# A change to a kernel

A Trainium2 kernel in raw Bass for eight cores. Each change is traced through the code before it is run; then its result is given, and at the end why.

## The inputs

From the reference program:

~~~python
kernel_name = 'mk_seq_preln_d1_jaxref_4096_05d227'
def setup_inputs(seed: int = 0):
    np.random.seed(seed)
    _w = jnp.asarray
    def _L0_attn_setup():
        import jax, jax.numpy as jnp
        import numpy as np
        DIM = 4096
        N_HEADS = 32
        HEAD_DIM = DIM // N_HEADS
        key = jax.random.key(seed)
        k0, k1, k2, k3, k4 = jax.random.split(key, 5)
        B, T = (2, 2048)
        x = jax.random.normal(k0, (B, T, DIM), dtype=jnp.float32)
        s = 1.0 / np.sqrt(DIM)
        wq = jax.random.normal(k1, (DIM, DIM), dtype=jnp.float32) * s
        wk = jax.random.normal(k2, (DIM, HEAD_DIM), dtype=jnp.float32) * s
        wv = jax.random.normal(k3, (DIM, HEAD_DIM), dtype=jnp.float32) * s
        wo = jax.random.normal(k4, (DIM, DIM), dtype=jnp.float32) * s
        return {'x': x, 'wq': wq, 'wk': wk, 'wv': wv, 'wo': wo}
    _L0_attn_in = _L0_attn_setup()
    def _L0_ffn_setup():
        import jax, jax.numpy as jnp
        import numpy as np
        B, S, D, O, E, R = (2, 4096, 4096, 4096, 8, 16)
        TOP_K = 2
        SCALING = 32.0 / 16.0
        key = jax.random.key(seed)
        k = jax.random.split(key, 6)
        x = jax.random.normal(k[0], (B, S, D), dtype=jnp.float32)
        W_base = jax.random.normal(k[1], (O, D), dtype=jnp.float32) * 0.02
        b_base = jax.random.normal(k[2], (O,), dtype=jnp.float32) * 0.02
        W_router = jax.random.normal(k[3], (E, D), dtype=jnp.float32) * 0.01
        lora_A = jax.random.normal(k[4], (E, R, D), dtype=jnp.float32) * (1.0 / np.sqrt(D))
        lora_B = jax.random.normal(k[5], (E, O, R), dtype=jnp.float32) * 0.02
        return {'x': x, 'W_base': W_base, 'b_base': b_base, 'W_router': W_router, 'lora_A': lora_A, 'lora_B': lora_B}
    _L0_ffn_in = _L0_ffn_setup()
    _d = {
        "L0_attn_x": _L0_attn_in["x"],
        "L0_attn_wq": _L0_attn_in["wq"],
        "L0_attn_wk": _L0_attn_in["wk"],
        "L0_attn_wv": _L0_attn_in["wv"],
        "L0_attn_wo": _L0_attn_in["wo"],
        "L0_ffn_W_base": _L0_ffn_in["W_base"],
        "L0_ffn_b_base": _L0_ffn_in["b_base"],
        "L0_ffn_W_router": _L0_ffn_in["W_router"],
        "L0_ffn_lora_A": _L0_ffn_in["lora_A"],
        "L0_ffn_lora_B": _L0_ffn_in["lora_B"],
    }
    _x0 = _d["L0_attn_x"]
    _d["L0_attn_x"] = jax.random.normal(jax.random.fold_in(jax.random.key(seed), 1), (1, 8192, 4096), dtype=_x0.dtype)
    del _x0
    return _d
~~~

## The kernel

This version passes the check below. Parts that the changes do not touch are left out, as marked.

~~~python
import contextlib
import numpy as np
import ml_dtypes
import concourse.bass as bass
import concourse.mybir as mybir
from concourse.bass_utils import run_bass_kernel_spmd
from concourse.alu_op_type import AluOpType as OP
F32 = mybir.dt.float32
BF16 = mybir.dt.bfloat16
AF = mybir.ActivationFunctionType
bf = ml_dtypes.bfloat16
D = 4096
# ... lines 13 to 15 left out
NEARLY = 8
NENT = 64
SCALE = 1.0 / float(np.sqrt(128.0))
# ... lines 19 to 26 left out
         + [(s, tt) for half in (LOW, HIGH) for s in (6, 7) for tt in half]
         + [(s, tt) for half in (LOW, HIGH) for s in (8, 9, 10) for tt in half]
         + [(s, tt) for s in range(11, 16) for tt in range(8)])
UNIT_OF = {u: n for n, u in enumerate(UNITS)}
FINAL_UNIT = [max(n for n, u in enumerate(UNITS) if u[0] == s) for s in range(16)]
QUARTER_UNIT = [UNIT_OF[(7, 3)] - 1 + (10 * k) // 16 for k in range(16)] + [
    UNIT_OF[(8, 0)] + (3 * k) // 4 for k in range(16)]
QUARTERS_AT = {n: [k for k in range(32) if QUARTER_UNIT[k] == n] for n in QUARTER_UNIT}
ROUTER_AT = {QUARTER_UNIT[4 * tt + 3] + 1: tt for tt in range(8)}
EXPERT_AT = {QUARTER_UNIT[4 * tt + 3] + 2: tt for tt in range(8)}
def n_batches(e):
    return e // 2 + 1
FIRST_BATCH = [sum(n_batches(x) for x in range(e)) for e in range(NENT + 1)]
NBATCH = FIRST_BATCH[NENT]
# ... lines 41 to 46 stand in the diff
        p -= NU
    return AT_POS.get(p)
def sums_of(e):
    n, first = (e + 1) // 4, FIRST_BATCH[e]
    parts = max(1, (n + 3) // 4)
    out = []
    for i in range(parts):
        size = n // parts + (i < n % parts)
        rest = (e + 1) % 4 if i == parts - 1 else 0
        out.append((e, first, size, rest >= 2, rest % 2 == 1))
        first += 2 * size
    return out
SUMS = [x for e in range(NENT) for x in sums_of(e)]
SUMS_BY = [sum(1 for x in SUMS if x[0] < e) for e in range(NENT + 1)]
def last_batch(k):
    e, first, size, pair, single = SUMS[k]
    return first + 2 * size + pair + single - 1
STEPS = [(k, i) for k in range(len(SUMS)) for i in range(1, max(SUMS[k][2], 1) + 1)]
def is_end(n):
    k, i = STEPS[n]
    return i == max(SUMS[k][2], 1)
END_STEP = {STEPS[n][0]: n for n in range(len(STEPS)) if is_end(n)}
STEP_OF = {}
for n, (k, i) in enumerate(STEPS):
    first = SUMS[k][1]
    reads = range(first + 2 * i if i > 1 else first, first + 2 * i + 2)
    for b in (range(first, last_batch(k) + 1) if is_end(n) else reads):
        STEP_OF.setdefault(b, n)
def sum_ticks():
    add, den, inv = [], [], []
    for n, (k, i) in enumerate(STEPS):
        e, first = SUMS[k][0], SUMS[k][1]
        if not is_end(n):
            add.append(first + 2 * i + 1)
            continue
        a = max(last_batch(k), den[SUMS[k - NRED][0]] if k >= NRED else 0)
        add.append(a)
        if k == SUMS_BY[e + 1] - 1:
            d = max(a + (6 if e >= 12 else 4), den[-1] + 1 if e else 0)
            den.append(d)
            inv.append((d, d + 1) if e >= 12 else (d, d))
    for b in range(NBATCH):
        old = before_in_slot(b)
        assert old is None or add[STEP_OF[old]] < b
    assert add == sorted(add)
    return add, den, inv
NRED = 4
ADD_TICK, DEN_TICK, INV_TICK = sum_ticks()
# ... lines 95 to 101 stand in the diff
        if b + 1 == FIRST_BATCH[e + 1]:
            copy.append(max(pv[b] - (e >= 12), INV_TICK[e - 1][1] if e else 0))
    assert all(pv[b] <= b + NU - 1 for b in range(NBATCH))
    return pv, copy
PV_TICK, COPY_TICK = weighted_ticks()
LAST_TICK = max(PV_TICK[-1], INV_TICK[-1][1], COPY_TICK[-1])
NBUF = 3
def buffer_uses():
    uses = []
    for tick in range(LAST_TICK + 1):
        if tick < NBATCH:
            uses.append(("scores", tick))
        uses += [("den", e) for e in range(NENT - 1) if DEN_TICK[e] == tick]
    buf = {u: n % NBUF for n, u in enumerate(uses)}
    before = {u: uses[n - NBUF] for n, u in enumerate(uses) if n >= NBUF}
    buf["den", NENT - 1] = 2
    before["den", NENT - 1] = [u for u in uses if buf[u] == 2][-1]
# ... lines 119 to 129 left out
def late_tick(tick):
    return NEARLY + (tick - WINDOW_0) // WINDOW, (tick - WINDOW_0) % WINDOW
HALVES = [(0, 0), (1, 0), (0, 1), (1, 1)] + [(ot, hh) for ot in range(2, 32) for hh in range(2)]
LAST_HALF = {ot: i for i, (ot, hh) in enumerate(HALVES)}
EARLY_QUARTER = {2 + (29 * j) // 16: j for j in range(4 * NEARLY)}
# ... lines 135 to 144 left out
        assert {u for u in at[:8 * k + 8] if u is not None} == set(range(8 * k + i + 1))
    return at
def build_nc():
    nc = bass.Bass("TRN2", target_bir_lowering=False)
    xown = nc.dram_tensor("xown", [1024, D], F32, kind="ExternalInput").ap()
    xt = nc.dram_tensor("xt", [NGROUP, 128, NCHUNK * 512], F32, kind="ExternalInput").ap()
    wqh = nc.dram_tensor("wqh", [32, 128, D], F32, kind="ExternalInput").ap()
    wkvh = nc.dram_tensor("wkvh", [128, NCHUNK * 256], F32, kind="ExternalInput").ap()
    woh = nc.dram_tensor("woh", [8, 128, NCHUNK * 512], F32, kind="ExternalInput").ap()
    wbh = nc.dram_tensor("wbh", [8, 128, NCHUNK * 512], F32, kind="ExternalInput").ap()
    bbase = nc.dram_tensor("bbase", [1, D], F32, kind="ExternalInput").ap()
    wra_in = nc.dram_tensor("wra", [128, NCHUNK * 136], F32, kind="ExternalInput").ap()
    bflat = nc.dram_tensor("bflat", [128, D], F32, kind="ExternalInput").ap()
# ... lines 158 to 163 stand in the diff
    held = contextlib.ExitStack()
    def left(stack, name, shape, dtype):
        return stack.enter_context(nc.sbuf_tensor(name, shape, dtype, side="left"))
    def right(stack, name, shape, dtype):
        return stack.enter_context(nc.sbuf_tensor(name, shape, dtype, side="right"))
    with held:
        ident = left(held, "identsb", [128, 128], BF16)
        masks = left(held, "masks", [128, 1024], BF16)
        accs = masks[:].bitcast(F32)
        diagneg, padneg = masks[:, 0:512], masks[:, 512:1024]
        ones = left(held, "ones", [128, 128], BF16)
        eps_t = left(held, "epst", [128, 1], F32)
        shift = left(held, "shift", [128, 1], F32)
        negS = left(held, "negS", [128, 2], F32)
        stats = left(held, "stats", [128, 48], F32)
        mvo = left(held, "mvo", [128, 16], F32)
        negmuo = left(held, "negmuo", [128, 8], F32)
        lnvo = left(held, "lnvo", [128, 8], F32)
        rstdo = left(held, "rstdo", [128, 8], F32)
        negmuro = left(held, "negmuro", [128, 8], F32)
        xnT = left(held, "xnT", [128, NCHUNK * 1024], BF16)
        KV = left(held, "KV", [128, 16384], BF16)
        qr = left(held, "qr", [128, 9 * 4096], BF16)
        pk = contextlib.ExitStack()
        kwork = right(pk, "kwork", [128, 5120], BF16)
        tsum = kwork[:, 0:2048]
        sqf, accx = kwork[:, 0:1024].bitcast(F32), kwork[:, 1024:2048].bitcast(F32)
# ... lines 191 to 196 stand in the diff
        xe1 = right(p2, "xe1", [128, 4096], BF16)
        p2.close()
        p3 = contextlib.ExitStack()
        uring = right(p3, "uring", [128, NU * 1024], BF16)
        red = [right(p3, f"red{i}", [128, 512], BF16) for i in range(NRED)]
        sinv = right(p3, "sinv", [128, 512], F32)
        praw = right(p3, "praw", [128, 512], F32)
        inv16 = right(p3, "inv16", [128, 16], F32)
        p3.close()
        pk.close()
        p4 = contextlib.ExitStack()
        xres = [right(p4, f"xres{i}", [128, 512], F32) for i in range(2)]
        xsum = [right(p4, f"xsum{i}", [128, 512], F32) for i in range(2)]
        x2q = [right(p4, f"x2q{i}", [128, 1024], F32) for i in range(2)]
        xn2q = [right(p4, f"xn2q{i}", [128, 1024], BF16) for i in range(2)]
        biasb = [right(p4, f"biasb{i}", [128, 512], F32) for i in range(2)] + [masks[:].bitcast(F32)]
        wra = right(p4, "wrasb", [128, NCHUNK * 136], BF16)
        h_wT = right(p4, "h_wT", [128, 1024], BF16)
        hw = right(p4, "hw", [128, 128], BF16)
        st2 = right(p4, "st2", [128, 8 * 48], F32)
        mv2 = right(p4, "mvn2", [128, 16], F32)
        negmu2 = right(p4, "negmu2", [128, 8], F32)
        rstd2 = right(p4, "rstdn2", [128, 8], F32)
        negmur2 = right(p4, "negmurn2", [128, 8], F32)
        lnv2 = right(p4, "lnvn2", [128, 8], F32)
        lg = right(p4, "lg", [128, 8], F32)
        m1 = right(p4, "m1", [128, 1], F32)
        negm1 = right(p4, "negm1", [128, 1], F32)
        ee = right(p4, "ee", [128, 8], F32)
        mask1 = right(p4, "mask1", [128, 8], F32)
        lg2 = right(p4, "lg2", [128, 8], F32)
        m2 = right(p4, "m2", [128, 1], F32)
        mask2 = right(p4, "mask2", [128, 8], F32)
        sel2 = right(p4, "sel2", [128, 8], F32)
        es = right(p4, "es", [128, 8], F32)
        ssum5 = right(p4, "ssum5", [128, 1], F32)
        srec = right(p4, "srec", [128, 1], F32)
        ww = right(p4, "ww", [128, 8], F32)
# ... lines 235 to 251 left out
        def u_t(b, n, at=0):
            s = (POS[b] % NU) * 1024 + at * 512
            return uring[:, s:s + n * 512]
# ... lines 255 to 267 left out
        def stat_bank(g):
            return esb if g < NEARLY else kvb
        def k_bank(g):
            return kps[g % 2] if g < NEARLY else kvb
        def v_bank(g):
            return vps[g % 2] if g < NEARLY else kvb
# ... lines 274 to 276 left out
        semstack = contextlib.ExitStack()
        def sem(name):
            return semstack.enter_context(nc.semaphore(f"sem_{name}"))
        with semstack:
            c_setup, g_const = sem("c_setup"), sem("g_const")
            c_xo = [sem(f"c_xo{i}") for i in range(4)]
            d_st, d_ag, d_nm, d_te = (sem(n) for n in ("d_st", "d_ag", "d_nm", "d_te"))
            a_lno, a_rso, a_nro, a_ap, a_te, p_tx = (
                sem(n) for n in ("a_lno", "a_rso", "a_nro", "a_ap", "a_te", "p_tx"))
            c_wkv, c_wkvl, p_S, a_S = sem("c_wkv"), sem("c_wkvl"), sem("p_S"), sem("a_S")
            c_wq = [sem(f"c_wq{i}") for i in range(2)]
            p_q, a_q = sem("p_q"), sem("a_q")
            c_xe = [sem(f"c_xe{i}") for i in range(2)]
# ... lines 290 to 295 stand in the diff
                sem(n) for n in ("p_k", "d_kr", "d_k", "p_v", "d_vr", "d_v", "p_vt", "a_vt"))
            p_sc, a_exp, p_pv, d_pv, d_t, d_red, p_den, d_rec, d_ri, d_rb, d_raw = (
                sem(n) for n in ("p_sc", "a_exp", "p_pv", "d_pv", "d_t", "d_red", "p_den", "d_rec", "d_ri", "d_rb", "d_raw"))
            c_w = [sem(f"c_w{i}") for i in range(3)]
            c_res = [sem(f"c_res{i}") for i in range(2)]
            c_sum = [sem(f"c_sum{i}") for i in range(2)]
            c_x2q = [sem(f"c_x2q{i}") for i in range(2)]
            c_wra, c_lb = sem("c_wra"), sem("c_lb")
            c_bias = [sem(f"c_bias{i}") for i in range(3)]
            p_y, d_y, d_bs, d_xb = sem("p_y"), sem("d_y"), sem("d_bs"), sem("d_xb")
            d_ag2, d_nm2, a_ln2, a_rs2, a_nr2, a_ap2 = (
                sem(n) for n in ("d_ag2", "d_nm2", "a_ln2", "a_rs2", "a_nr2", "a_ap2"))
            p_tx2, d_te2, p_r, a_lgx, d_rt, a_ee, d_hw, p_ht, a_ht = (
                sem(n) for n in ("p_tx2", "d_te2", "p_r", "a_lgx", "d_rt", "a_ee", "d_hw", "p_ht", "a_ht"))
# ... lines 310 to 312 left out
            def after_attention(e):
                e.wait_ge(p_pv, NBATCH)
                e.wait_ge(p_den, NENT)
                e.wait_ge(d_raw, NENT)
# ... lines 317 to 320 left out
            def pe(t):
# ... lines 322 to 340 left out
                def stat_part(g, part, xs):
                    t.wait_ge(d_sq, 8 * (g - NEARLY) + part + 1)
# ... lines 343 to 352 left out
                    if part == 7:
                        t.wait_ge(p_sq, 8 * (g - NEARLY) + 8)
                        t.nop().then_inc(p_st, 1)
                def mean(g):
                    if g >= NEARLY:
                        t.wait_ge(a_st, g - NEARLY + 1)
                        if g == NEARLY:
# ... lines 360 to 368 left out
                def mean_square(g):
                    if g >= NEARLY:
# ... lines 371 to 383 left out
                def early_quarter(j):
# ... lines 385 to 395 left out
                    if q == 3:
                        k.then_inc(p_k, 1)
# ... lines 398 to 436 left out
                def late_part(tick):
                    g, o = late_tick(tick)
                    if not NEARLY <= g < NGROUP:
                        return
                    if o in STAT_AT:
                        part = STAT_AT[o]
                        jq = 4 * (g - NEARLY) + part // 2
# ... lines 444 to 451 left out
                    if o in KEY_AT:
# ... lines 453 to 456 left out
                        jq = 4 * (g - NEARLY) + c // 8
                        ins = t.matmul(kvb, wkv_late(c, 0), xl[jq % NL][:, (c % 8) * 512:(c % 8 + 1) * 512],
                                       start=(c == 0), stop=(c == NCHUNK - 1))
                        if c == NCHUNK - 1:
                            ins.then_inc(p_k, 1)
                    if o in VALUE_AT:
# ... lines 463 to 465 left out
                        jq = 4 * (g - NEARLY) + c // 8
# ... lines 467 to 472 left out
                def free_buffer(what, n):
                    old = BEFORE.get((what, n))
                    if old is None:
                        return
                    if old[0] == "scores":
                        t.wait_ge(a_exp, old[1] + 1)
                    else:
                        t.wait_ge(d_rec, old[1] + 1)
                def scores(b):
                    e, tiles = BATCHES[b]
                    if b == 0:
                        t.wait_ge(a_q, 64)
                        t.wait_ge(c_mask, 32)
                    if b == 1:
# ... lines 487 to 499 stand in the diff
                            ins = t.matmul(to, ident[:], m[:], start=False, stop=m is masks[-1])
# ... lines 501 to 518 stand in the diff
                    ins.then_inc(p_den, 1)
                weighed, done = 0, 0
                for b in range(LAST_TICK + 1):
                    if b < NBATCH:
                        scores(b)
                    while weighed < NBATCH and PV_TICK[weighed] <= b:
                        weighted(weighed)
                        weighed += 1
                    while done < NENT - 1 and DEN_TICK[done] <= b:
                        denominators(done)
                        done += 1
                    if b < NBATCH:
                        late_part(b)
                assert weighed == NBATCH and done == NENT - 1
# ... lines 533 to 556 left out
                t.wait_ge(a_exp, NBATCH)
                for n, (s, tt) in enumerate(UNITS):
                    if n == 1:
                        denominators(NENT - 1)
# ... lines 561 to 581 left out
                    ins.then_inc(p_y, 1)
            def act(s):
# ... lines 584 to 601 left out
                    s.wait_ge(p_tx, n + 1)
                    s.copy(xnT3[:, 8 * q:8 * q + 8, tt * 128:(tt + 1) * 128],
                           ptx[n % 4].rearrange("p (c n) -> p c n", c=8)).then_inc(a_te, 1)
                def copy_query(hid):
                    ot, hh = HALVES[hid]
                    s.wait_ge(p_q, hid + 1)
                    s.copy(qr[:, 4096 + hh * 16384:4096 + (hh + 1) * 16384].rearrange(
                               "p (k h r) -> p k h r", k=32, h=32)[:, :, ot, :],
                           qps[hid % 2].rearrange("p (k r) -> p k r", k=32)).then_inc(a_q, 1)
                def early_squares(j, r):
                    if r == 0:
                        s.wait_ge(c_xe[j % 2], 16 * (j // 2 + 1))
                    if 8 * j + r >= 1:
                        s.wait_ge(d_as, 8 * j + r)
# ... lines 616 to 623 stand in the diff
                    s.copy(kB[:], kvb).then_inc(a_mu, 1)
                def inverse_std(g):
                    s.wait_ge(d_var, g + 1)
                    s.activation(kC[:], kC[:], AF.Ln, bias=eps_t[:], scale=1.0).then_inc(a_lnk, 1)
                    s.wait_ge(a_lnk, g + 1)
                    s.activation(kC[:], kC[:], AF.Exp, bias=0.0, scale=-0.5).then_inc(a_rsk, 1)
                def copy_values(g):
                    s.wait_ge(p_vt, g + 1)
                    s.copy(KV[:, 8192 + g * 512:8192 + (g + 1) * 512],
                           kvb.bitcast(BF16)[:, 0:512]).then_inc(a_vt, 1)
                own_norm(0)
                for tt in range(8):
                    if tt + 1 < 8:
                        own_norm(tt + 1)
# ... lines 638 to 648 left out
                        s.wait_ge(p_S, 1)
                        s.activation(negS[:], kvb[:, 0:2], AF.Identity, bias=0.0,
                                     scale=-1.0).then_inc(a_S, 1)
                    j = EARLY_QUARTER.get(hid - 1)
                    if j is not None and j % 4 == 3:
                        copy_mean(j // 4)
                        inverse_std(j // 4)
                    j = EARLY_QUARTER.get(hid - 3)
                    if j is not None and j % 4 == 3:
                        copy_values(j // 4)
                    if now is not None:
                        for r in range(4, 8):
                            early_squares(now, r)
# ... lines 662 to 672 stand in the diff
                    g, o = late_tick(tick)
                    if not NEARLY <= g < NGROUP:
                        return
                    if o == STAT_COPY_AT:
                        copy_stats(g)
                    if o == MEAN_COPY_AT:
                        copy_mean(g)
                    if o == INVERSE_AT:
                        inverse_std(g)
                    if o == VALUE_COPY_AT:
                        copy_values(g)
                for b in range(NBATCH):
                    exponentials(b)
# ... lines 686 to 738 left out
            def dve(v):
                after_setup(v)
                def own_stats(tt):
# ... lines 742 to 750 left out
                    v.tensor_scalar(negmuo[:, tt:tt + 1], mvo[:, 2 * tt:2 * tt + 1], -1.0, None,
                                    OP.mult).then_inc(d_nm, 1)
# ... lines 753 to 757 left out
                def early_sums(j, r):
                    g, q, k = j // 4, j % 4, 8 * j + r
                    x = xe[j % 2][:, r * 512:(r + 1) * 512]
                    first, last = q == 0 and r == 0, q == 3 and r == 7
# ... lines 762 to 767 left out
                    if first:
                        v.tensor_copy(accx, x).then_inc(d_ax, 1)
                    else:
                        v.tensor_tensor(kA if last else accx, accx, x, OP.add).then_inc(d_ax, 1)
# ... lines 772 to 774 left out
                    if first:
                        v.tensor_copy(accs, sqf).then_inc(d_as, 1)
                    else:
                        v.tensor_tensor(kC if last else accs, accs, sqf, OP.add).then_inc(d_as, 1)
                def squares(g, part, xs):
                    if 8 * (g - NEARLY) + part >= 1:
                        v.wait_ge(p_sq, 8 * (g - NEARLY) + part)
                    x = xs[:, (part % 2) * 2048:(part % 2 + 1) * 2048]
                    v.tensor_tensor(sq, x, x, OP.mult).then_inc(d_sq, 1)
                def variance(g):
                    v.wait_ge(a_mu, g + 1)
                    v.wait_ge(p_ex, g + 1)
                    v.tensor_tensor(kC[:], kB[:], kB[:], OP.mult).then_inc(d_mm, 1)
                    v.wait_ge(d_mm, g + 1)
                    v.tensor_tensor(kC[:], stat_bank(g), kC[:], OP.subtract).then_inc(d_var, 1)
                def scaled_mean(g):
# ... lines 791 to 808 stand in the diff
                        v.wait_ge(p_vt, g)
                    v.scalar_tensor_tensor(vT[:], kB[:], negS[:, 1:2], kA[:],
                                           OP.mult, OP.add).then_inc(d_v, 1)
                own_stats(0)
                own_stats(1)
                for tt in range(8):
                    if tt + 2 < 8:
                        own_stats(tt + 2)
                    own_copy(4 * tt + 1)
                    own_copy(4 * tt + 3)
                for hid in range(2, 64):
                    now = EARLY_QUARTER.get(hid)
                    if now is not None:
                        for r in range(4):
                            early_sums(now, r)
                    j = EARLY_QUARTER.get(hid - 1)
                    if j is not None and j % 4 == 3:
                        g = j // 4
                        variance(g)
                        scaled_mean(g)
                        keys(g)
                        values(g)
                    if now is not None:
                        for r in range(4, 8):
                            early_sums(now, r)
                folds = 0
# ... lines 835 to 843 stand in the diff
                    nonlocal folds
# ... lines 845 to 855 stand in the diff
                        x = tsum if size >= 2 else u_t(first, 4)
                        v.tensor_tensor(half, x[:, 0:1024], x[:, 1024:2048], OP.add).then_inc(d_t, 1)
                        folds += 1
                        v.wait_ge(d_t, folds)
                    if size and pair:
                        v.tensor_tensor(half, half, u_t(rest, 2), OP.add).then_inc(d_t, 1)
                        folds += 1
                        v.wait_ge(d_t, folds)
                    if not size and not pair:
                        v.tensor_copy(to, u_t(rest, 1)).then_inc(d_red, 1)
                    elif not single:
                        v.tensor_tensor(to, half[:, 0:512], half[:, 512:1024], OP.add).then_inc(d_red, 1)
                    else:
                        v.tensor_tensor(to, half[:, 0:512], half[:, 512:1024], OP.add).then_inc(d_t, 1)
# ... lines 870 to 884 stand in the diff
                                 sinv[:].rearrange("p (b j) -> p b j", b=16)[:, :, 0:1]).then_inc(d_ri, 1)
                def normalise(e):
                    tt, k8 = e // 8, e % 8
                    v.wait_ge(d_ri, e + 1)
                    v.transpose(sinv[:].rearrange("p (b j) -> p b j", b=16),
                                inv16[:].unsqueeze(2).to_broadcast([128, 16, 32])).then_inc(d_rb, 1)
                    v.wait_ge(d_rb, e + 1)
                    v.wait_ge(d_pv, e + 1)
                    v.tensor_tensor(raw3[:, tt, :].rearrange("p (h k r) -> p h k r", h=32, k=8)[:, :, k8, :],
                                    praw[:].rearrange("p (h r) -> p h r", h=32),
                                    sinv[:].rearrange("p (h r) -> p h r", h=32),
                                    OP.mult).then_inc(d_raw, 1)
                def late_part(tick):
                    g, o = late_tick(tick)
                    if not NEARLY <= g < NGROUP:
                        return
                    if o in SQUARES_AT:
                        part = SQUARES_AT[o]
                        jq = 4 * (g - NEARLY) + part // 2
                        v.wait_ge(c_xl[jq % NL], 16 * (jq // NL + 1))
                        squares(g, part, xl[jq % NL])
                    if o == VARIANCE_AT:
                        variance(g)
                    if o == SCALED_MEAN_AT:
                        scaled_mean(g)
                    if o == KEYS_AT:
                        keys(g)
# ... lines 912 to 918 stand in the diff
                        if inverted == normalised:
                            invert(inverted)
                            inverted += 1
                        if INV_TICK[normalised][1] > b:
                            break
                        if copied == normalised:
                            copy_weighted(copied)
                            copied += 1
                        normalise(normalised)
                        normalised += 1
                    while copied < NENT and COPY_TICK[copied] <= b:
                        copy_weighted(copied)
                        copied += 1
# ... lines 932 to 937 left out
                assert steps_done == len(STEPS) and normalised == NENT and copied == NENT
                def copy_quarter(n):
                    tt, q = n // 4, n % 4
                    v.wait_ge(p_tx2, n + 1)
                    if q == 0:
                        v.wait_ge(p_y, UNIT_OF[(7, tt)] + 1)
                    v.tensor_copy(qr[:, tt * 4096 + q * 1024:tt * 4096 + (q + 1) * 1024],
                                  ptq[n % 2]).then_inc(d_te2, 1)
                def route(tt):
# ... lines 947 to 952 left out
                    v.tensor_scalar(negm1[:], m1[:], -1.0, None, OP.mult).then_inc(d_rt, 1)
                    v.wait_ge(d_rt, r0 + 2)
                    v.tensor_scalar(mask1[:], lg[:], m1[:], None, OP.is_equal).then_inc(d_rt, 1)
                    v.wait_ge(d_rt, r0 + 3)
                    v.scalar_tensor_tensor(lg2[:], mask1[:], -1e30, lg[:], OP.mult,
                                           OP.add).then_inc(d_rt, 1)
# ... lines 959 to 961 left out
                    v.tensor_scalar(mask2[:], lg2[:], m2[:], None, OP.is_equal).then_inc(d_rt, 1)
# ... lines 963 to 974 left out
                    v.tensor_scalar(ww[:], es[:], srec[:], 2.0, OP.mult, OP.mult).then_inc(d_rt, 1)
# ... lines 976 to 979 left out
                    v.tensor_tensor(hw[:].rearrange("p (e r) -> p e r", e=8),
                                    pr[:, 8:136].rearrange("p (e r) -> p e r", e=8),
                                    ww[:].unsqueeze(2).to_broadcast([128, 8, 16]),
                                    OP.mult).then_inc(d_hw, 1)
                after_attention(v)
                for n, (s, tt) in enumerate(UNITS):
                    for k in QUARTERS_AT.get(n, ()):
                        copy_quarter(k)
                    if n in ROUTER_AT:
                        route(ROUTER_AT[n])
                    v.wait_ge(c_res[n % 2], 16 * (n // 2 + 1))
                    if s >= 8:
                        v.wait_ge(c_bias[s % 3], 16 * ((s - 8) // 3 + 1))
# ... lines 993 to 1003 stand in the diff
                        v.wait_ge(d_y, n + 1)
                        v.bn_stats(st2[:, tt * 48 + s * 6:tt * 48 + (s + 1) * 6],
                                   xsum[n % 2][:]).then_inc(d_bs, 1)
                    if s == 7:
                        v.wait_ge(d_bs, n + 1)
                        v.bn_aggr(mv2[:, 2 * tt:2 * tt + 2],
                                  st2[:, tt * 48:(tt + 1) * 48]).then_inc(d_ag2, 1)
                        v.wait_ge(d_ag2, tt + 1)
                        v.tensor_scalar(negmu2[:, tt:tt + 1], mv2[:, 2 * tt:2 * tt + 1], -1.0, None,
                                        OP.mult).then_inc(d_nm2, 1)
            def pool(g):
                g.memset(ones[:], 1.0).then_inc(g_const, 1)
                g.memset(eps_t[:], EPS).then_inc(g_const, 1)
# ... lines 1017 to 1037 left out
                def load_late(jq):
                    if jq >= NL:
                        g.wait_ge(p_vq, jq - NL + 1)
                    g.dma_start(xl[jq % NL],
                                xt[NEARLY + jq // 4][:, (jq % 4) * 4096:(jq % 4 + 1) * 4096]).then_inc(
# ... lines 1043 to 1061 left out
                for hid in range(2, 64):
# ... lines 1063 to 1066 left out
                    if j is not None and j + 2 < 4 * NEARLY:
# ... lines 1068 to 1072 left out
                for jq in range(2, 4 * (NGROUP - NEARLY)):
                    load_late(jq)
                g.wait_ge(p_vq, 4 * (NGROUP - NEARLY))
# ... lines 1076 to 1084 left out
                for n in range(3, 16):
                    g.wait_ge(p_y, FINAL_UNIT[n - 3] + 1)
# ... lines 1087 to 1090 left out
            def sp(s):
                s.dma_start(ident[:], ident_in).then_inc(c_setup, 16)
                for tt in range(8):
                    if tt >= 4:
                        s.wait_ge(a_ap, tt - 3)
                    s.dma_start(xst[tt % 4], xown[tt * 128:(tt + 1) * 128, :]).then_inc(c_xo[tt % 4], 16)
                def load_residual(n):
                    s_, tt = UNITS[n]
                    if n >= 2:
                        s.wait_ge(d_y, n - 1)
                    if s_ < 8:
                        src = xown[tt * 128:(tt + 1) * 128, s_ * 512:(s_ + 1) * 512]
                    else:
                        stored(s, s_ - 8, tt)
                        src = x2scr[tt * 128:(tt + 1) * 128, (s_ - 8) * 512:(s_ - 7) * 512]
                    s.dma_start(xres[n % 2][:], src).then_inc(c_res[n % 2], 16)
# ... lines 1107 to 1112 stand in the diff
                load_residual(0)
                load_residual(1)
                for n, (s_, tt) in enumerate(UNITS):
                    s.wait_ge(d_y, n + 1)
                    dst = x2scr if s_ < 8 else out_d
                    s.dma_start(dst[tt * 128:(tt + 1) * 128, (s_ % 8) * 512:(s_ % 8 + 1) * 512],
                                xsum[n % 2][:]).then_inc(c_sum[n % 2], 16)
                    if n + 2 < 128:
                        load_residual(n + 2)
                s.wait_ge(c_sum[0], 1024)
                s.wait_ge(c_sum[1], 1024)
            with nc.Block() as block:
                @block.tensor
                def _(t):
# ... lines 1127 to 1141 left out
def kernel(L0_attn_x, L0_attn_wq, L0_attn_wk, L0_attn_wv, L0_attn_wo,
           L0_ffn_W_base, L0_ffn_b_base, L0_ffn_W_router, L0_ffn_lora_A,
           L0_ffn_lora_B):
    x = np.ascontiguousarray(np.asarray(L0_attn_x, dtype=np.float32).reshape(T, D))
    wq = np.asarray(L0_attn_wq, dtype=np.float32)
    wk = np.asarray(L0_attn_wk, dtype=np.float32)
    wv = np.asarray(L0_attn_wv, dtype=np.float32)
    wo = np.asarray(L0_attn_wo, dtype=np.float32)
    wb = np.asarray(L0_ffn_W_base, dtype=np.float32)
    bb = np.asarray(L0_ffn_b_base, dtype=np.float32)
    wr = np.asarray(L0_ffn_W_router, dtype=np.float32)
    la_ = np.asarray(L0_ffn_lora_A, dtype=np.float32)
    lb = np.asarray(L0_ffn_lora_B, dtype=np.float32)
    def slices(w, width):
        n = w.shape[1] // width
        return np.ascontiguousarray(
            w.reshape(NCHUNK, 128, n, width).transpose(2, 1, 0, 3).reshape(n, 128, NCHUNK * width))
    wqh = slices(wq, 128)
    woh = slices(wo, 512)
    wbh = slices(wb.T, 512)
    wkvh = slices(np.concatenate([wk, wv], axis=1), 256)[0]
    wra = slices(np.concatenate([wr, la_.reshape(128, D)], axis=0).T, 136)[0]
    bbase = np.ascontiguousarray(bb[None, :])
    bflat = np.ascontiguousarray(lb.transpose(0, 2, 1).reshape(128, D))
# ... lines 1166 to 1171 stand in the diff
    if not _NC_CACHE:
        _NC_CACHE.append(build_nc())
    nc = _NC_CACHE[0]
    xu = x.reshape(512, 16, D)
    in_maps = []
    for i in range(8):
        xp = np.zeros((512, 16, D), np.float32)
        for p, u in enumerate(core_layout(i)):
            if u is not None:
                xp[p] = xu[u]
# ... lines 1182 to 1188 stand in the diff
        })
    res = run_bass_kernel_spmd(nc, in_maps, core_ids=list(range(8)))
    out = np.empty((64, 8, 16, D), np.float32)
    for i in range(8):
        out[:, i] = np.asarray(res.results[i]["out"]).reshape(64, 16, D)
    return out.reshape(1, T, D)
~~~

## The check

Each version is built for the chip and then run in the instruction-level simulator with its race detector on. The run must end, and the outputs must be finite and agree with the reference within bounds. A version can fail by a data race, a semaphore race, a deadlock, NaN or inf, wrong values, a read of memory that it has not written, or a refusal by the build. The simulator fills memory that was never written with NaN and refuses most reads of bytes that still belong to an earlier tile.

## Change 1, to the kernel above

~~~diff
--- before.py
+++ after.py
@@ -41,6 +41,11 @@
 BATCHES = [(e, [j for j in (2 * b, 2 * b + 1) if j <= e]) for e in range(NENT) for b in range(n_batches(e))]
 POS = [sum(2 * ((n_batches(x) + 1) // 2) for x in range(e)) + i for e in range(NENT) for i in range(n_batches(e))]
 AT_POS = {p: b for b, p in enumerate(POS)}
+MASKED_FROM = 12
+FIRSTS = {FIRST_BATCH[e]: e for e in range(MASKED_FROM, NENT)}
+LASTS = {FIRST_BATCH[e + 1] - 1: e for e in range(MASKED_FROM, NENT)}
+def masks_by(b):
+    return sum(1 for x in FIRSTS if x <= b) + sum(1 for x in LASTS if x <= b)
 def before_in_slot(b):
     p = POS[b] - NU
     while p >= 0 and p not in AT_POS:
@@ -95,7 +100,7 @@
 def weighted_ticks():
     pv, copy = [], []
     for b, (e, tiles) in enumerate(BATCHES):
-        t = b + 3
+        t = b + 3 + (b in LASTS)
         if b == FIRST_BATCH[e] and e >= 1:
             t = max(t, copy[e - 1] + (4 if e >= 12 else 2))
         pv.append(max(t, pv[-1] if b else 0))
@@ -158,6 +163,8 @@
     ident_in = nc.dram_tensor("identc", [128, 128], BF16, kind="ExternalInput").ap()
     diag_in = nc.dram_tensor("diagc", [128, 512], BF16, kind="ExternalInput").ap()
     pad_in = nc.dram_tensor("padc", [128, 512], BF16, kind="ExternalInput").ap()
+    keep_in = nc.dram_tensor("keepc", [128, 512], BF16, kind="ExternalInput").ap()
+    real_in = nc.dram_tensor("realc", [128, 1], F32, kind="ExternalInput").ap()
     sel_in = nc.dram_tensor("selc", [128, 256], F32, kind="ExternalInput").ap()
     out_d = nc.dram_tensor("out", [1024, D], F32, kind="ExternalOutput").ap()
     x2scr = nc.dram_tensor("x2scr", [1024, D], F32).ap()
@@ -191,6 +198,8 @@
         kA, kB, kC = (kwork[:, 2048 + i * 1024:3072 + i * 1024].bitcast(F32) for i in range(3))
         sel = right(pk, "selsb", [128, 256], F32)
         mean_w = sel[:, 0:128]
+        keep = right(pk, "keep", [128, 512], BF16)
+        real = right(pk, "real", [128, 1], F32)
         vT = right(pk, "vT", [128, 512], BF16)
         p2 = contextlib.ExitStack()
         wq = [right(p2, f"wq{i}", [128, D], BF16) for i in range(2)]
@@ -290,6 +299,7 @@
             c_xl = [sem(f"c_xl{i}") for i in range(NL)]
             d_sq, p_sq, p_eq, p_vq = sem("d_sq"), sem("p_sq"), sem("p_eq"), sem("p_vq")
             a_sqf, d_as, d_ax, c_mask, c_sel = (sem(n) for n in ("a_sqf", "d_as", "d_ax", "c_mask", "c_sel"))
+            c_keep, d_mk = sem("c_keep"), sem("d_mk")
             p_st, a_st, p_mu, a_mu, p_ex = (sem(n) for n in ("p_st", "a_st", "p_mu", "a_mu", "p_ex"))
             d_mm, d_var, a_lnk, a_rsk, d_mr = (sem(n) for n in ("d_mm", "d_var", "a_lnk", "a_rsk", "d_mr"))
             p_k, d_kr, d_k, p_v, d_vr, d_v, p_vt, a_vt = (
@@ -487,13 +497,13 @@
                         t.wait_ge(d_k, NEARLY)
                     if b == 2:
                         t.wait_ge(d_v, NEARLY)
+                    free_buffer("scores", b)
                     if e % 4 == 0 and e in tiles:
                         t.wait_ge(d_k, e // 4 + 1)
                         t.wait_ge(a_vt, e // 4 + 1)
-                    free_buffer("scores", b)
                     for i, j in enumerate(tiles):
                         to = big[BUF["scores", b]][:, i * 512:(i + 1) * 512]
-                        masks = [m for m, on in ((padneg, j == 0), (diagneg, j == e)) if on]
+                        masks = [m for m, on in ((padneg, j == 0), (diagneg, j == e)) if on and e < MASKED_FROM]
                         ins = t.matmul(to, key_tile(j), qr[:, 4096 + e * 512:4096 + (e + 1) * 512],
                                        start=True, stop=not masks)
                         for m in masks:
@@ -501,18 +511,20 @@
                     ins.then_inc(p_sc, 1)
                 def weighted(b):
                     e, tiles = BATCHES[b]
+                    t.wait_ge(a_exp, b + 1)
+                    if b in FIRSTS or b in LASTS:
+                        t.wait_ge(d_mk, masks_by(b))
+                    if b == FIRST_BATCH[e] and e >= 1:
+                        t.wait_ge(d_pv, e)
                     if b == 0:
                         t.wait_ge(d_v, NEARLY)
-                    if b == FIRST_BATCH[e] and e >= 1:
-                        t.wait_ge(d_pv, e)
-                    t.wait_ge(a_exp, b + 1)
                     for i, j in enumerate(tiles):
                         ins = t.matmul(ppv, value_tile(j), u_t(b, 1, i),
                                        start=(j == 0), stop=(j == e))
                     ins.then_inc(p_pv, 1)
                 def denominators(e):
+                    t.wait_ge(d_red, END_STEP[SUMS_BY[e + 1] - 1] + 1)
                     free_buffer("den", e)
-                    t.wait_ge(d_red, END_STEP[SUMS_BY[e + 1] - 1] + 1)
                     for k in range(SUMS_BY[e], SUMS_BY[e + 1]):
                         ins = t.matmul(big[BUF["den", e]][:, 0:512], ones[:], red[k % NRED][:],
                                        start=(k == SUMS_BY[e]), stop=(k == SUMS_BY[e + 1] - 1))
@@ -616,8 +628,8 @@
                     s.activation(sqf, xe[j % 2][:, r * 512:(r + 1) * 512], AF.Square,
                                  bias=0.0, scale=1.0).then_inc(a_sqf, 1)
                 def copy_stats(g):
+                    s.wait_ge(p_st, g - NEARLY + 1)
                     s.wait_ge(d_v, g)
-                    s.wait_ge(p_st, g - NEARLY + 1)
                     s.copy(kA[:], stat_bank(g)).then_inc(a_st, 1)
                 def copy_mean(g):
                     s.wait_ge(p_mu, g + 1)
@@ -662,11 +674,11 @@
                 def exponentials(b):
                     e, tiles = BATCHES[b]
                     n = len(tiles) * 512
+                    s.wait_ge(p_sc, b + 1)
                     old = before_in_slot(b)
                     if old is not None:
                         s.wait_ge(p_pv, old + 1)
                         s.wait_ge(d_red, STEP_OF[old] + 1)
-                    s.wait_ge(p_sc, b + 1)
                     s.activation(u_t(b, len(tiles)), big[BUF["scores", b]][:, 0:n], AF.Exp, bias=shift[:],
                                  scale=SCALE).then_inc(a_exp, 1)
                 def late_part(tick):
@@ -791,18 +803,18 @@
                     v.wait_ge(a_rsk, g + 1)
                     v.tensor_tensor(kB[:], kB[:], kC[:], OP.mult).then_inc(d_mr, 1)
                 def keys(g):
+                    v.wait_ge(p_k, g + 1)
                     v.wait_ge(d_mr, g + 1)
-                    v.wait_ge(p_k, g + 1)
                     v.tensor_tensor(kA[:], k_bank(g), kC[:], OP.mult).then_inc(d_kr, 1)
                     v.wait_ge(d_kr, g + 1)
                     v.scalar_tensor_tensor(KV[:, g * 512:(g + 1) * 512], kB[:], negS[:, 0:1], kA[:],
                                            OP.mult, OP.add).then_inc(d_k, 1)
                 def values(g):
-                    v.wait_ge(d_k, g + 1)
                     if g < NEARLY:
                         v.wait_ge(p_v, g + 1)
                     else:
                         v.wait_ge(p_vq, 4 * (g - NEARLY) + 4)
+                    v.wait_ge(d_k, g + 1)
                     v.tensor_tensor(kA[:], v_bank(g), kC[:], OP.mult).then_inc(d_vr, 1)
                     v.wait_ge(d_vr, g + 1)
                     if g >= 1:
@@ -835,9 +847,11 @@
                 def add_quad(n):
                     k, i = STEPS[n]
                     first = SUMS[k][1]
+                    v.wait_ge(a_exp, first + 2 * i + 2)
+                    if SUMS[k][0] >= MASKED_FROM:
+                        v.wait_ge(d_mk, masks_by(first))
                     if n >= 1:
                         v.wait_ge(d_red, n)
-                    v.wait_ge(a_exp, first + 2 * i + 2)
                     x = u_t(first, 4) if i == 1 else tsum
                     v.tensor_tensor(tsum, x, u_t(first + 2 * i, 4), OP.add).then_inc(d_red, 1)
                 def end_sum(n):
@@ -845,11 +859,13 @@
                     k = STEPS[n][0]
                     e, first, size, pair, single = SUMS[k]
                     rest = first + 2 * size
+                    v.wait_ge(a_exp, last_batch(k) + 1)
+                    if e >= MASKED_FROM:
+                        v.wait_ge(d_mk, masks_by(last_batch(k)))
+                    if n >= 1:
+                        v.wait_ge(d_red, n)
                     if k >= NRED:
                         v.wait_ge(p_den, SUMS[k - NRED][0] + 1)
-                    if n >= 1:
-                        v.wait_ge(d_red, n)
-                    v.wait_ge(a_exp, last_batch(k) + 1)
                     to = red[k % NRED][:]
                     half = tsum[:, 0:1024] if size else u_t(rest, 2)
                     if size:
@@ -870,15 +886,22 @@
                         folds += 1
                         v.wait_ge(d_t, folds)
                         v.tensor_tensor(to, to, u_t(rest + pair, 1), OP.add).then_inc(d_red, 1)
+                def drop_pads(b):
+                    v.wait_ge(a_exp, b + 1)
+                    v.tensor_scalar(u_t(b, 1), u_t(b, 1), real[:, 0:1], None, OP.mult).then_inc(d_mk, 1)
+                def drop_later_keys(b):
+                    u = u_t(b, 1, len(BATCHES[b][1]) - 1)
+                    v.wait_ge(a_exp, b + 1)
+                    v.tensor_tensor(u[96:128, :], u[96:128, :], keep[96:128, :], OP.min).then_inc(d_mk, 1)
                 def copy_weighted(e):
+                    v.wait_ge(p_pv, FIRST_BATCH[e + 1])
                     if e >= 1:
                         v.wait_ge(d_raw, e)
-                    v.wait_ge(p_pv, FIRST_BATCH[e + 1])
                     v.tensor_copy(praw[:], ppv).then_inc(d_pv, 1)
                 def invert(e):
+                    v.wait_ge(p_den, e + 1)
                     if e >= 1:
                         v.wait_ge(d_raw, e)
-                    v.wait_ge(p_den, e + 1)
                     v.transpose(sinv[:], big[BUF["den", e]][:, 0:512]).then_inc(d_rec, 1)
                     v.wait_ge(d_rec, e + 1)
                     v.reciprocal(inv16[:].unsqueeze(2),
@@ -912,7 +935,12 @@
                     if o == VALUES_AT:
                         values(g)
                 steps_done, inverted, normalised, copied = 0, 0, 0, 0
+                v.wait_ge(c_keep, 32)
                 for b in range(LAST_TICK + 1):
+                    if b in FIRSTS:
+                        drop_pads(b)
+                    if b in LASTS:
+                        drop_later_keys(b)
                     if b < NBATCH:
                         late_part(b)
                     while normalised < NENT and INV_TICK[normalised][0] <= b:
@@ -993,11 +1021,11 @@
                         v.tensor_tensor(xres[n % 2][:], xres[n % 2][:], biasb[s % 3][:],
                                         OP.add).then_inc(d_xb, 1)
                         v.wait_ge(d_xb, n - 63)
+                    v.wait_ge(p_y, n + 1)
                     if n >= 2:
                         v.wait_ge(c_sum[n % 2], 16 * (n // 2))
                     if 2 <= n < 66:
                         v.wait_ge(d_bs, n - 1)
-                    v.wait_ge(p_y, n + 1)
                     v.tensor_tensor(xsum[n % 2][:], yps[n % NB], xres[n % 2][:],
                                     OP.add).then_inc(d_y, 1)
                     if s < 8:
@@ -1107,6 +1135,8 @@
                 s.wait_ge(d_as, 32 * NEARLY)
                 s.dma_start(diagneg[:], diag_in).then_inc(c_mask, 16)
                 s.dma_start(padneg[:], pad_in).then_inc(c_mask, 16)
+                s.dma_start(keep[:], keep_in).then_inc(c_keep, 16)
+                s.dma_start(real[:], real_in).then_inc(c_keep, 16)
                 s.wait_ge(p_ex, NEARLY)
                 s.dma_start(sel[:], sel_in).then_inc(c_sel, 16)
                 after_attention(s)
@@ -1166,6 +1196,7 @@
     ident = np.eye(128, dtype=bf)
     key, col = np.arange(128)[:, None], np.arange(512)[None, :]
     diag = np.ascontiguousarray(np.where(key - 112 > col % 16, MASKED, 0.0).astype(bf))
+    keep = np.ascontiguousarray(np.where(key - 112 > col % 16, 0.0, 3e38).astype(bf))
     sel = np.zeros((128, 256), np.float32)
     sel[[0, 32], 0:128] = 1.0 / D
     sel[[64, 96], 128:256] = 1.0 / D
@@ -1182,7 +1213,9 @@
         xt = np.ascontiguousarray(
             xp.reshape(NGROUP, 512, NCHUNK, 128).transpose(0, 3, 2, 1).reshape(NGROUP, 128, NCHUNK * 512))
         pad = np.where((key >= 16 * i) & (key < 112), MASKED, 0.0) + 0.0 * col
+        real = np.ascontiguousarray(np.where((key >= 16 * i) & (key < 112), 0.0, 1.0).astype(np.float32))
         in_maps.append({
+            "keepc": keep, "realc": real,
             "xown": np.ascontiguousarray(xu[i::8].reshape(1024, D)), "xt": xt, "wqh": wqh, "wkvh": wkvh,
             "woh": woh, "wbh": wbh, "bbase": bbase, "wra": wra, "bflat": bflat, "identc": ident,
             "diagc": diag, "padc": np.ascontiguousarray(pad.astype(bf)), "selc": sel,
~~~

### Trace

1. The diff in order.
 - `MASKED_FROM = 12`, `FIRSTS`, `LASTS`, `masks_by(b)`: host-side counts for a new semaphore `d_mk`.
 - `weighted_ticks`: last batches of e >= 12 get tick b + 4 in place of b + 3.
 - New DRAM inputs `keepc` [128,512] BF16 and `realc` [128,1] F32; new SBUF tensors `keep`, `real` in `pk`; new semaphores `c_keep`, `d_mk`.
 - `scores`: mask matmuls only for e < 12; `free_buffer` moved before the `d_k`/`a_vt` waits.
 - `weighted`: waits reordered, `d_mk` wait added. `denominators`, `copy_stats`, `exponentials`, `keys`, `values`, `copy_weighted`, `invert` and the output loop: two or three waits change places.
 - `add_quad`, `end_sum`: `d_mk` waits added.
 - `drop_pads`, `drop_later_keys`: new Vector instructions, in place on the `uring` slots.
 - Vector loop: wait on `c_keep` 32, then the drops at the head of a tick.
 - SP: two loads. Host: `keep` and `real` arrays.

2. Swapped waits. Each swap leaves the same set of waits before the same instruction, on one in-order queue. A semaphore value once reached by monotonic increments stays reached, so the order within the set cannot change what holds when the instruction starts. These close.

3. Mask counts. For e = 12, n_batches = 7, so the first and last batches differ for every e >= 12. Tick order on Vector is first of 12, last of 12, first of 13, and so on; each drop adds 1. `masks_by` at the last batch of 12 is 1 + 1 = 2, at the first batch of 13 it is 3, at the last batch of 63 it is 52 + 52 = 104. Increments come from Vector alone, in queue order, and waits are `wait_ge`. `weighted(b)` waits for its own drop: closed.

4. Do the drops deadlock? `drop_pads(b)` at Vector tick b waits for `a_exp` b + 1. ACT's exponential b needs `p_sc` b + 1, and for a reused slot `p_pv` of the old batch and `d_red` of its step; the assertion `add[STEP_OF[old]] < b` puts that step in an earlier Vector tick. PE's scores b needs a buffer used three uses before. With a denominator at tick b - 3 between, its `d_rec` comes from `invert` at Vector tick INV_TICK[0] = b - 3, ahead of tick b. `weighted` of a last batch at tick b + 4 needs the drop at Vector tick b, whose inputs are PE scores b. `assert all(pv[b] <= b + NU - 1 ...)` still guards the later tick. No cycle appears.

5. Operands. `drop_later_keys`: both SBUF inputs start at partition 96, one quadrant, so the hang rule of the Trainium skill's VectorE page does not apply. Values: min with 3e38 keeps the exponential, min with 0.0 gives 0; keys with key - 112 > col % 16 lie at partitions 113 to 127, inside 96:128. Pad rows get factor 0. For key 16*i <= key < 112 this equals the old pad mask. Correct in value.

6. Who writes `keep` and `real`? SP loads both with 16 each on `c_keep`; Vector waits for 32 before its loop. A later reuse of those bytes by `p4` tensors is behind `after_attention`, which waits `p_pv` NBATCH, and the last `weighted` follows `d_mk` 104. Space grows by 1024 + 4 bytes per partition in `pk`; the total cannot be formed from the printed lines.

7. Slot reuse after the drops: the next exponential in a slot waits `p_pv` of the old batch, which follows its drop. Closed.

8. Readers of masked slots on Vector: does `add_quad` wait for every drop that it reads? Its waits are `a_exp >= first + 2 * i + 2`, `d_mk >= masks_by(first)` and `d_red >= n`. It reads `u_t(first + 2 * i, 4)`, that is batches first + 2i and first + 2i + 1. `add_quad` serves i < size, so its largest batch is first + 2*size - 1. For (e + 1) % 4 == 0, `rest` is 0 and that batch is `last_batch(k)`, the last batch of e, a member of `LASTS`.

9. By hand for e = 15: n = 4, parts = max(1, 7 // 4) = 1, size 4, rest 0, F = FIRST_BATCH[15] = 64 (sum of e//2 + 1 for e below 15: 1+1+2+2+3+3+4+4+5+5+6+6+7+7+8 = 64). Batches 64 to 71. Step i = 3 reads u_t(70, 4), batches 70 and 71. `LASTS` holds 71. `masks_by(64)`: firsts 12, 13, 14, 15 make 4, lasts of 12, 13, 14 make 3, total 7. The drop on batch 71 takes `d_mk` to 8. The step waits only for 7.

10. Order in the queue: ADD_TICK is first + 2i + 1 = 64 + 7 = 71. At tick 71 Vector issues `drop_later_keys(71)` at the head, then the late part, the normalisations, then the steps due. So the adder follows the drop, reading partitions 96:128 of the same 512 columns that the drop writes in place. `d_red >= n` is met by step i = 2 at tick 69, before the drop. `a_exp` 72 concerns the input of the drop, not its output.

11. Might something between them imply the completion? `invert(14)`: `a` for e = 14 is its last batch 63 (or the red-slot bound if larger), d = 69, normalise tick 70; `weighted(71)`, whose `p_pv` would carry the drop, is at tick 75. Nothing printed at tick 71 waits for `d_mk` 8 or later Vector work. The late part of that tick lies on left-out constants, but the pattern repeats for e = 19, 23, ..., 63. For e = 19: two sums of sizes 3 and 2; the second starts at FIRST + 6, its i = 1 step reads FIRST + 8 and FIRST + 9, the last batch, and again `masks_by(FIRST + 6)` omits the last drop.

12. Does queue order close it? The Trainium skill's VectorE page states that the pipeline drain does not make a same-engine read-after-write safe and names a semaphore among what removes the stale read; the programming rules call same-engine waits often required. The kernel's own `d_t` and `d_red` waits between consecutive adds follow that. The drop and the add are therefore unordered.

13. `end_sum` waits `masks_by(last_batch(k))`, so it is covered: for e = 12 the end reads the remainder batch with the drop counted. Only the quad step is short.

14. Weighing. Values, counts, operands and schedule hold. The one fault is the read-after-write between `drop_later_keys` and `add_quad` for e % 4 == 3 from e = 15 on, present on every schedule of the instruction stream and visible to a race detector on SBUF. The forecast is a data race on the `uring` slot of the last batch.

Verdict before the run: it fails with a data race (chance of passing: 8 in 100).

### Result

The version was refused by the build.

~~~text
AssertionError: ran out of SBUF while allocating tensor xe1 (dt.bfloat16[128, 4096]); need 8192B, have 8032B (base=191584, top=199616)
  line 1204, in kernel: _NC_CACHE.append(build_nc())
  line 206, in build_nc: xe1 = right(p2, "xe1", [128, 4096], BF16)
  line 175, in right: return stack.enter_context(nc.sbuf_tensor(name, shape, dtype, side="right"))
~~~

## Trying a fix

The build stops at `xe1`: it needs 8192 bytes per partition and 8032 are free, so 160 are missing. Change 1 set this off by adding `keep`, 512 BF16 or 1024 bytes, and `real`, 4 bytes before any padding, to `pk`, below the `p2` tensors. For `xe1` alone a repair must free 160 bytes, without aliasing a live tensor. The `keep` array depends only on `col % 16`, so 16 columns, 32 bytes, hold it all; a step-0 view repeats them 32 times. That frees 992 and needs no new ordering, whereas moving the load into `p3` would. The refusal also hid the fault of steps 8 to 13: `add_quad` waits for `masks_by(first)`, 7 at e = 15, i = 3, though batch 71's drop is count 8. The wait must count through batch `first + 2 * i + 1`.

~~~diff
--- before.py
+++ after.py
@@ -164,5 +164,5 @@
     diag_in = nc.dram_tensor("diagc", [128, 512], BF16, kind="ExternalInput").ap()
     pad_in = nc.dram_tensor("padc", [128, 512], BF16, kind="ExternalInput").ap()
-    keep_in = nc.dram_tensor("keepc", [128, 512], BF16, kind="ExternalInput").ap()
+    keep_in = nc.dram_tensor("keepc", [128, 16], BF16, kind="ExternalInput").ap()
     real_in = nc.dram_tensor("realc", [128, 1], F32, kind="ExternalInput").ap()
     sel_in = nc.dram_tensor("selc", [128, 256], F32, kind="ExternalInput").ap()
@@ -199,5 +199,5 @@
         sel = right(pk, "selsb", [128, 256], F32)
         mean_w = sel[:, 0:128]
-        keep = right(pk, "keep", [128, 512], BF16)
+        keep = right(pk, "keep", [128, 16], BF16)
         real = right(pk, "real", [128, 1], F32)
         vT = right(pk, "vT", [128, 512], BF16)
@@ -850,5 +850,5 @@
                     v.wait_ge(a_exp, first + 2 * i + 2)
                     if SUMS[k][0] >= MASKED_FROM:
-                        v.wait_ge(d_mk, masks_by(first))
+                        v.wait_ge(d_mk, masks_by(first + 2 * i + 1))
                     if n >= 1:
                         v.wait_ge(d_red, n)
@@ -893,5 +893,7 @@
                     u = u_t(b, 1, len(BATCHES[b][1]) - 1)
                     v.wait_ge(a_exp, b + 1)
-                    v.tensor_tensor(u[96:128, :], u[96:128, :], keep[96:128, :], OP.min).then_inc(d_mk, 1)
+                    u3 = u[96:128, :].rearrange("p (h r) -> p h r", h=32)
+                    v.tensor_tensor(u3, u3, keep[96:128, :].unsqueeze(1).to_broadcast([32, 32, 16]),
+                                    OP.min).then_inc(d_mk, 1)
                 def copy_weighted(e):
                     v.wait_ge(p_pv, FIRST_BATCH[e + 1])
@@ -1197,5 +1199,5 @@
     key, col = np.arange(128)[:, None], np.arange(512)[None, :]
     diag = np.ascontiguousarray(np.where(key - 112 > col % 16, MASKED, 0.0).astype(bf))
-    keep = np.ascontiguousarray(np.where(key - 112 > col % 16, 0.0, 3e38).astype(bf))
+    keep = np.ascontiguousarray(np.where(key - 112 > col[:, 0:16], 0.0, 3e38).astype(bf))
     sel = np.zeros((128, 256), np.float32)
     sel[[0, 32], 0:128] = 1.0 / D
~~~

Space for `xe1` becomes 8032 + 992 = 9024 bytes against 8192. The `p3` total rests on `NU`, which is not printed; with 8 it is 24640 of 25408 bytes. The new `d_mk` count names only drops issued by the head of the step's own tick, so Vector cannot block itself. The risks are the middle-dimension broadcast and a cycle through left-out late ticks, since a drop now precedes `late_part`. Both seem less likely than a pass. Chance of passing: 77 in 100.

The patched version passed the check.

The run confirms that the kernel builds with the 16-column `keep` and ends with correct values; it was not run on a chip. The patch cures the shortage and keeps masking on Vector. The forecast's `p3` total and its late ticks rested on left-out lines; the pass shows that neither stops this version. No run tested the `masks_by(first + 2 * i + 1)` hunk alone, so it is not proven, though the code calls for it.

## Why change 1 failed

What decides the case is the peak of a stack. `pk` is still open when `p2` stacks `wq` (2 × 8192 bytes) and then `xe1` on the right side, so every byte added to `pk` adds to that peak. Without `keep` and `real` the gap is at least 8032 + 1028 = 9060 bytes, and `xe1` fits; that room protected the earlier kernel. No wait or schedule matters to this refusal.

The trace in hindsight. Step 6 went wrong: "the total cannot be formed from the printed lines". The left tensors (`identsb` to `qr`) and the right ones (`kwork`, `sel`, `keep`, `real`, `vT`, two `wq`) are printed. With NCHUNK = 4096 / 128 = 32 and 32-byte padding (assumed), they come to 175072 and 29728 bytes. The Trainium skill's SBUF page gives 224 − 16 KiB = 212992 usable, leaving 8192, exactly what `xe1` needs. The message shows 160 bytes less; the sum does not explain those. With no slack, 1024 new bytes were the first thing to suspect.

Step 14's "The one fault" falls with it: a refusal by the build comes before any race report.

Steps 8 to 12 recount correctly. That race was never reported, since the failing version produced no program to run. It is likely real, and the patched version does not have it.

To carry over. When a change adds a tensor to a stack that stays open under later allocations, add up every printed tensor of both sides that is open at the peak, in bytes, against the usable partition size before tracing any wait. A constant with a repeating pattern deserves a look at its full stored width.
